# A change to a kernel

A Trainium2 kernel in raw Bass. Each change is traced through the code before it is run; then its result is given, and at the end why.

## The inputs

From the reference program:

~~~python
kernel_name = 'mk_gnn_preln_d2_gnn_r32_54ad1f'
~~~

The reference program's inputs, by name, type and shape:

~~~text
x: float32 [3125, 128]
src: int32 [100000]
dst: int32 [100000]
edge_attr_64: float32 [100000, 64]
edge_weight: float32 [100000]
edge_weight_n2: float32 [100000]
L0_gnn_cond: float32 [2]
L0_gnn_U_W: float32 [3, 128, 322]
L0_gnn_U_b: float32 [3, 128]
L0_gnn_Wih: float32 [3, 384, 128]
L0_gnn_Whh: float32 [3, 384, 128]
L0_gnn_bih: float32 [3, 384]
L0_gnn_bhh: float32 [3, 384]
L1_gnn_decay_lam: float32 [1]
~~~

## The kernel

This version passes the check below. Parts that the changes do not touch are left out, as marked.

~~~python
import concourse.bass as bass
from concourse import mybir
from contextlib import ExitStack
N, E, F, FE = 3125, 100000, 128, 64
ROUNDS = 3
P = 128
HI = -(-N // P)
NP = HI * P
WD = 7
KEYS = WD * HI
WPB = 8
BD = WPB * WD
BCOLS = HI * BD
NBLK = -(-N // BD)
ND = NBLK * BD
NWIN = NBLK * WPB
QUAD = 4
STEP = 2
TAKE = STEP * P
WT = 4
WPT = NWIN // WT
NCH = -(-E // P)
CT = -(-NCH // P)
NCP = CT * P
FULLCH = E // P
REC = 5
NODST = 4095
BIG = 1024.0
NBODY = NBLK // 2
WPTURN = 2 * WPB
QPB = WPTURN // QUAD
GE = 512
GJ = GE // P
SETS = 4
ERING = 7
GROUP_AT = (5, 7, 8, 10, 11, 13, 14)
FURTHER_AT = 4
NG = NBODY * ERING
GT = 2
GPT = NG // GT
FULLG = E // GE
GTAIL = E - FULLG * GE
SW = 32
EA = FE + 1
HB = 7
HALF = HB * BD
NHALF = NBLK // HB
NSUP = NHALF // 2
EPS = 1e-5
assert NG == FULLG + 1 and TAKE >= KEYS
def build(nc, x, src, dst, edge_attr, dt_in, norm_in, cond, U_W, U_b, Wih, Whh, bih, bhh, lam, out):
    f32, bf16, i32 = mybir.dt.float32, mybir.dt.bfloat16, mybir.dt.int32
    f16 = mybir.dt.float16
    ALU, ACT, AX = mybir.AluOpType, mybir.ActivationFunctionType, mybir.AxisListType
    ctx = ExitStack()
    with ctx:
        def sb(name, shape, dt=f32):
            return ctx.enter_context(nc.sbuf_tensor(name, shape, dt))
        def pb(name, shape):
            return ctx.enter_context(nc.psum_tensor(name, shape, f32))
        def sem(name):
            return ctx.enter_context(nc.semaphore(name))
        mat_dram = nc.dram_tensor("mat_dram", [NBLK, 2, P, BCOLS], f32, kind="Internal").ap()
        rec_dram = nc.dram_tensor("rec_dram", [NCP * P, REC], f32, kind="Internal").ap()
        dst_dram = nc.dram_tensor("dst_dram", [NCP, P], i32, kind="Internal").ap()
        ident = sb("ident", [P, P])
        ones = sb("ones", [P, P])
        x_nat = sb("x_nat", [P, HI, F])
        h_nat = sb("h_nat", [P, HI, F])
        hT = sb("hT", [P, NP])
        degB = sb("degB", [P, ND])
        sumE = sb("sumE", [EA, ND + SW])
        stats = sb("stats", [P, HI, 6])
        mv = sb("mv", [P, HI, 2])
        rstd = sb("rstd", [P, HI])
        TABW = WPTURN + NWIN
        startTab = sb("startTab", [1, TABW], i32)
        furtherTab = sb("furtherTab", [1, TABW], i32)
        beforeTab = sb("beforeTab", [1, TABW], i32)
        grpFirst = sb("grpFirst", [1, NBODY, 8], i32)
        grpFurther = sb("grpFurther", [1, NG], i32)
        grpBefore = sb("grpBefore", [1, NG], i32)
        turnTab = sb("turnTab", [1, NBODY + 1], i32)
        iotaLo = sb("iotaLo", [P, P], f16)
        iotaKey = sb("iotaKey", [P, KEYS], f16)
        winBase = sb("winBase", [P, TABW])
        iotaS = sb("iotaS", [P, SW])
        further = sb("further", [P, N // SW + 1])
        dstG = sb("dstG", [P, NG, GJ])
        AREA = 2 * HB * BCOLS
        area = sb("area", [P, AREA])
        def carve(at, cols, dt=f32):
            v = area[:, at:at + cols]
            return v if dt == f32 else v.bitcast(dt)
        ROW = CT * P
        def take_rows(at, dt=f32, t=CT, e=P):
            return carve(at, t * e, dt).rearrange("p (t e) -> p t e", t=t)
        rowDst, rowSrc, rowHi, rowLoI = (take_rows(n * ROW, i32) for n in range(4))
# ... lines 99 to 110 left out
        m1 = sb("m1", [P, NCP])
        cLess = sb("cLess", [P, NCP])
        cPlus = sb("cPlus", [P, NCP])
        chMM = sb("chMM", [P, 2, CT])
        gMM = sb("gMM", [P, 2, GT])
        winLo = sb("winLo", [P, WT])
        winHi = sb("winHi", [P, WT])
        loHi = sb("loHi", [P, 2, WT])
        rowIdx = sb("rowIdx", [P, 2, WT], i32)
        posLH = sb("posLH", [P, 2, WT])
        colTab = sb("colTab", [P, 2, WT])
        colInt = sb("colInt", [P, WT], i32)
        rowTab = sb("rowTab", [1, 4, NWIN])
        zrow = sb("zrow", [1, NWIN])
        lamB = sb("lamB", [P, 1])
        lamN = sb("lamN", [P, 1])
        condB = sb("condB", [P, 2])
        mscale = sb("mscale", [P, HI])
        at = 0
        def take(cols, dt=f32):
            nonlocal at
            v = carve(at, cols, dt)
            at += cols
            return v
        hot = [[take(STEP * P // 2, bf16).rearrange("p (j c) -> p j c", j=STEP) for _ in range(4)] for _ in range(SETS)]
        KP = KEYS + 1
        key = [take(STEP * KP // 2, bf16).rearrange("p (j c) -> p j c", j=STEP) for _ in range(SETS)]
        xhot = [take(P // 2, bf16) for _ in range(4)]
        xkey = take(KP // 2, bf16)
        stage = [take(4 * BCOLS).rearrange("p (c m s d) -> p c m s d", c=2, m=2, s=HI) for _ in range(2)]
# ... lines 141 to 145 left out
        xrec = take(REC)
        xkeyrel = take(1)
        assert at <= AREA
        ebuf = sb("ebuf", [P, ERING, GJ, EA])
        at = 0
# ... lines 151 to 165 left out
        bank = [pb(f"bank{i}", [P, 512]) for i in range(8)]
        psWin, psE, psXC, psXW = bank[0:4], bank[4:6], bank[6], bank[7]
# ... lines 168 to 210 left out
        xhot_ready = sem("xhot_ready")
        xhot_used = sem("xhot_used")
        xrec_in = sem("xrec_in")
        xkeyrel_ready = sem("xkeyrel_ready")
        x_added = sem("x_added")
# ... lines 216 to 218 left out
        win_out = sem("win_out")
# ... lines 220 to 242 left out
        AHEAD = 2
        NTB = -(-HI // 4)
        MOST = NCH * WPTURN + ERING * (N // SW)
        def batch(b):
            return 4 * b, min(4, HI - 4 * b)
        def wait(eng, s, v):
            if not (isinstance(v, int) and v <= 0):
                eng.wait_ge(s, v)
        def entry_regs(eng, name):
            return [eng.alloc_register(f"{name}_entry{n}") for n in range(QUAD)]
        def read4(eng, regs, row, most):
            eng.load(regs, row)
            return [eng.snap(g, min_val=0, max_val=most) for g in regs]
        block = ctx.enter_context(nc.Block())
        @block.sync
        def _(sp):
# ... lines 259 to 273 left out
            sp.dma_start(rowG[k:k + 1, 1, 0:GTAIL],
                         dst[FULLG * GE:E].rearrange("(p e) -> p e", p=1)).then_inc(rows_in, 16)
            sp.dma_start(lamB[:, :], lam.rearrange("(o c) -> o c", o=1).broadcast_to([P, 1])).then_inc(small_in, 16)
            sp.dma_start(condB[:, :], cond.rearrange("(o c) -> o c", o=1).broadcast_to([P, 2])).then_inc(small_in, 16)
            sp.wait_ge(xpad_ready, 1)
            sp.dma_start(x_nat[:, 0:HI - 1, :],
                         x[0:(HI - 1) * P, :].rearrange("(t p) f -> p t f", p=P)).then_inc(x_in, 16)
            sp.dma_start(x_nat[0:N - (HI - 1) * P, HI - 1, :], x[(HI - 1) * P:N, :]).then_inc(x_in, 16)
            sp.wait_ge(rows_in, 15 * 16)
            sp.dma_start(dst_dram.rearrange("(t p) e -> p t e", p=P), rowDst).then_inc(dst_stored, 16)
            def load_group(g, r, partitions=P):
                sp.dma_start(ebuf[0:partitions, r, :, 0:FE],
                             edge_attr[bass.ds(g * GE, partitions * GJ), :].rearrange("(p j) f -> p j f", j=GJ)
                             ).then_inc(e_in[r], 16)
# ... lines 288 to 294 left out
            def load_records(i, k):
                starts = read4(sp, regs, startTab[0:1, bass.ds(i * WPTURN + (WPTURN + k * QUAD), QUAD)], E + 2 * P)
                for v in range(QUAD):
                    sp.dma_start(recs[:, k * QUAD + v, :, :].rearrange("p j f -> p (j f)"),
                                 rec_dram[bass.ds(starts[v], TAKE), :].rearrange("(p j) f -> p (j f)", j=STEP)
                                 ).then_inc(rec_in[k], 16)
            sp.wait_ge(rec_stored, 16)
            sp.wait_ge(tables_ready, 1)
            for k in range(QPB):
                load_records(0, k)
            def further_records(i):
                any_further = sp.value_load(turnTab[0:1, bass.ds(i, 1)], min_val=0, max_val=MOST)
                with sp.If(any_further > 0):
                    for v in range(WPTURN):
                        w = i * WPTURN + v
                        nx = sp.value_load(furtherTab[0:1, bass.ds(w, 1)], min_val=0, max_val=NCH)
                        with sp.If(nx > 0):
                            xb = sp.value_load(beforeTab[0:1, bass.ds(w, 1)], min_val=0, max_val=NCH * NWIN)
                            e0 = sp.value_load(startTab[0:1, bass.ds(w, 1)], min_val=0, max_val=E)
                            with sp.Fori(0, nx) as n:
                                sp.wait_ge(xhot_used, xb + n + AHEAD)
                                at = nc.s_assert_within(e0 + n * P + TAKE, 0, NCP * P - P)
                                sp.dma_start(xrec, rec_dram[bass.ds(at, P), :]).then_inc(xrec_in, 16)
            def store_turn(i, parity):
                sp.wait_ge(win_out, i * WPTURN + (WPTURN + SETS))
                sp.wait_ge(turn_ready, i + 2)
                b = i * 2 if isinstance(i, int) else nc.s_assert_within(i * 2, 0, NBLK - 2)
                sp.dma_start(mat_dram[bass.ds(b, 2), :, :, :].rearrange("o m p n -> p (o m) n"),
                             stage[parity].rearrange("p c m s d -> p (c m) (s d)")).then_inc(stored, 16)
            def turn(i, parity, partitions, first=None):
                further_records(i)
                for k in range(QPB):
                    if k == 1 and first is not None:
                        with sp.If(first > 0):
                            store_turn(i - 1, 1 - parity)
# ... lines 330 to 345 left out
            store_turn(NBODY - 1, 1)
            sp.wait_ge(stored, 16 * (NBODY + 2))
            sp.wait_ge(win_done, NWIN + SETS)
            sp.wait_ge(e_added, NG + AHEAD)
            def load_weights(k):
                sp.dma_start(unat, U_W[k, :, :]).then_inc(w_in, 16)
                sp.dma_start(ihnat, Wih[k, :, :].rearrange("(g a) b -> a g b", a=P)).then_inc(w_in, 16)
                sp.dma_start(hhnat, Whh[k, :, :].rearrange("(g a) b -> a g b", a=P)).then_inc(w_in, 16)
                sp.dma_start(bnat[:, 0:1], U_b[k, :].rearrange("(a o) -> a o", o=1)).then_inc(w_in, 16)
                sp.dma_start(bnat[:, 1:4], bih[k, :].rearrange("(g a) -> a g", a=P), allow_slow_non_contiguous=True).then_inc(w_in, 16)
                sp.dma_start(bnat[:, 4:7], bhh[k, :].rearrange("(g a) -> a g", a=P), allow_slow_non_contiguous=True).then_inc(w_in, 16)
            def load_half(m, j, J, c):
                wait(sp, prod_done, J - 1)
                sp.dma_start(strm[c].rearrange("p b s d -> p b (s d)"),
                             mat_dram[bass.ds(j * HB, HB), m, :, :].rearrange("b p n -> p b n")
                             ).then_inc(strm_in[c], 16)
            load_weights(0)
            for k in range(ROUNDS + 1):
# ... lines 364 to 366 left out
                if 0 < k < ROUNDS:
                    sp.wait_ge(h_ready, k * NHALF + AHEAD)
                    load_weights(k)
                with sp.Fori(1, NSUP) as i:
# ... lines 371 to 382 left out
        def _(pool):
            def iota(out_ap, pattern, base=0, channel=0):
                return nc.gpsimd.iota(out_ap, pattern=pattern, base=base, channel_multiplier=channel,
                                      allow_small_or_imprecise_dtypes=True)
            nc.gpsimd.memset(x_nat[:, HI - 1, :], 0.0).then_inc(xpad_ready, 1)
            nc.gpsimd.memset(ident[:, :], 0.0).then_inc(const_ready, 1)
            nc.gpsimd.memset(ebuf[:, :, :, :], 1.0).then_inc(const_ready, 1)
# ... lines 390 to 413 left out
            def per_row(w, j0, j1, f):
                return recs[:, w, j0:j1, f:f + 1].broadcast_to([P, j1 - j0, P])
# ... lines 416 to 423 left out
        def _(act):
# ... lines 425 to 438 left out
            def norm_apply(n):
                act.wait_ge(scale_ready, n)
                for t in range(HI):
                    nc.scalar.activation(h_nat[:, t, :], x_nat[:, t, :], ACT.Relu, bias=mscale[:, t:t + 1],
                                         scale=rstd[:, t:t + 1]).then_inc(norm_ready, 1)
# ... lines 444 to 448 left out
            def window_out(i, parity, u):
                w, s, d = i * WPTURN + u, u % SETS, u % WPB * WD
                if u == 0:
                    act.wait_ge(stored, i * 16 + 16)
                act.wait_ge(win_done, w + (1 + SETS))
                nc.scalar.copy(stage[parity][:, u // WPB, :, :, d:d + WD],
                               psWin[s][:, 0:2 * KEYS].rearrange("p (m d s) -> p m s d", m=2, s=HI)).then_inc(win_out, 1)
# ... lines 456 to 481 left out
            def product_out(J, c):
                act.wait_ge(prod_done, J + 1)
                nc.scalar.copy(agg0[c][:, :], psP[c][:, 0:HALF]).then_inc(prod_out, 1)
            def message_out(J, c):
                act.wait_ge(msg_done, J + 1)
                nc.scalar.copy(agg[c][:, :], psM[:, 0:HALF]).then_inc(agg_ready, 1)
            def gates(J, c):
                act.wait_ge(gates_done, J + 1)
                nc.scalar.activation(gate[:, 0, :], psR[:, 0:HALF], ACT.Sigmoid, bias=brz[:, 0:1])
                nc.scalar.activation(gate[:, 1, :], psZ[:, 0:HALF], ACT.Sigmoid, bias=brz[:, 1:2]).then_inc(rz_ready, 1)
                act.wait_ge(cand_in, J + 1)
                nc.scalar.activation(gate[:, 2, :], gate[:, 3, :], ACT.Tanh, bias=bnat[:, 3:4]).then_inc(cand_ready, 1)
            for k in range(ROUNDS):
# ... lines 495 to 498 left out
                J = k * NHALF
# ... lines 500 to 525 left out
        def _(dve):
            steps = [0]
            def link(ins):
                steps[0] += 1
                ins.then_inc(step_done, 1)
                dve.wait_ge(step_done, steps[0])
# ... lines 532 to 541 left out
            dve.wait_ge(lam_ready, 1)
            nc.vector.tensor_scalar(lamN[:, :], lamN[:, :], -1.0, None, ALU.mult).then_inc(lam_ready, 1)
            dve.wait_ge(rows_in, 15 * 16)
            nc.vector.tensor_reduce(chMM[:, 0, :], rowDst, AX.X, ALU.min)
# ... lines 546 to 549 left out
            def diagonal(n, value, size):
                wait(dve, diag_spread, n - 1)
                nc.vector.tensor_scalar(diag[0:size, n % 2, 0:size], ident[0:size, 0:size], value, None,
                                        ALU.mult).then_inc(diag_ready, 1)
            for k in range(2):
                for t in range(CT):
# ... lines 556 to 559 left out
            for q in range(3):
                nc.vector.tensor_copy(wbf[q], rowW).then_inc(part_ready, 1)
                if q == 0:
                    nc.vector.scalar_tensor_tensor(rowRec[:, :, :, 1], rowDst, float(HI), rowHi, ALU.mult,
                                                   ALU.add).then_inc(key_ready, 1)
                if q < 2:
                    dve.wait_ge(part_ready, q + 1)
                    link(nc.vector.tensor_tensor(rowW, rowW, wbf[q], ALU.subtract))
            for k, dest in enumerate((chMinB, chMaxB)):
                dve.wait_ge(diag_spread, CT * (k + 1))
                nc.vector.tensor_copy(dest[:, 0:512], bank[2 * k][:, :])
                nc.vector.tensor_copy(dest[:, 512:NCP], bank[2 * k + 1][:, 0:NCP - 512]).then_inc(spread_out, 1)
            dve.wait_ge(spread_out, 2)
            dve.wait_ge(const_ready, 4)
            W, C = slice(0, WPT), slice(0, NCH)
# ... lines 575 to 593 left out
            def norm_stats(n):
                for t in range(HI):
                    last = nc.vector.bn_stats(stats[:, t, :], x_nat[:, t, :])
                link(last)
                for t in range(HI):
                    last = nc.vector.bn_aggr(mv[:, t, :], stats[:, t, :])
                link(last)
                nc.vector.tensor_scalar(mv[:, :, 1], mv[:, :, 1], EPS, None, ALU.add).then_inc(var_ready, 1)
                dve.wait_ge(std_ready, n)
                link(nc.vector.reciprocal(rstd[:, :], rstd[:, :]))
                nc.vector.scalar_tensor_tensor(mscale[:, :], mv[:, :, 0], -1.0, rstd[:, :], ALU.mult,
                                               ALU.mult).then_inc(scale_ready, 1)
            dve.wait_ge(x_in, 32)
            norm_stats(1)
# ... lines 608 to 624 left out
            link(nc.vector.tensor_reduce(posLH[W, :, :], rel[W], AX.X, ALU.max))
            link(nc.vector.tensor_scalar(posLH[W, 0, :], posLH[W, 0, :], -1.0, BIG, ALU.mult, ALU.add))
            link(nc.vector.tensor_scalar(posLH[W, 0, :], posLH[W, 0, :], float(P), None, ALU.min))
            link(nc.vector.scalar_tensor_tensor(posLH[W, :, :], loHi[W, :, :], float(P), posLH[W, :, :],
                                                ALU.mult, ALU.add))
            nc.vector.tensor_copy(colTab[W, 0, :], posLH[W, 0, :])
            link(nc.vector.tensor_tensor(posLH[W, 1, :], posLH[W, 1, :], posLH[W, 0, :], ALU.subtract))
            link(nc.vector.tensor_scalar(posLH[W, 1, :], posLH[W, 1, :], float(P - 1 - TAKE), 0.0, ALU.add, ALU.max))
            link(nc.vector.tensor_copy(colInt[W, :], posLH[W, 1, :]))
            link(nc.vector.tensor_single_scalar(colInt[W, :], colInt[W, :], 7, ALU.arith_shift_right))
            nc.vector.tensor_copy(colTab[W, 1, :], colInt[W, :]).then_inc(lohi_ready, 1)
            dve.wait_ge(lohi_turned, 1)
            R = [rowTab[:, n, :] for n in range(4)]
            nc.vector.tensor_copy(startTab[:, WPTURN:TABW], bank[0][0:1, 0:NWIN])
            nc.vector.tensor_copy(R[1], bank[1][0:1, 0:NWIN])
            nc.vector.tensor_copy(R[0][:, 0:NG], bank[2][0:1, 0:NG])
            link(nc.vector.tensor_copy(R[3][:, 0:NG], bank[2][0:1, NG:2 * NG]))
            nc.vector.tensor_copy(furtherTab[:, WPTURN:TABW], R[1])
            winSum, turnSum = R[3][:, NG:NG + NBODY], R[3][:, NG + NBODY:NG + 2 * NBODY + 1]
            for tab in (startTab, furtherTab, beforeTab):
                nc.vector.memset(tab[:, 0:WPTURN], 0)
            nc.vector.memset(turnSum[:, NBODY:NBODY + 1], 0.0)
            nc.vector.tensor_reduce(winSum, R[1].rearrange("p (i w) -> p i w", w=WPTURN), AX.X, ALU.add)
            link(nc.vector.tensor_tensor_scan(R[2], R[1], zrow[:, :], 0.0, ALU.add, ALU.add))
            link(nc.vector.tensor_tensor(beforeTab[:, WPTURN:TABW], R[2], R[1], ALU.subtract))
            G = [rowTab[:, n, 0:NG] for n in range(4)]
            nc.vector.memset(grpFirst[:, :, ERING:8], 0)
            nc.vector.tensor_copy(grpFirst[:, :, 0:ERING], G[0].rearrange("p (b r) -> p b r", r=ERING))
            link(nc.vector.tensor_tensor(grpFurther[:, :], G[3], G[0], ALU.subtract))
            link(nc.vector.tensor_single_scalar(grpFurther[:, :], grpFurther[:, :], 5, ALU.arith_shift_right))
            link(nc.vector.tensor_copy(G[1], grpFurther[:, :]))
            nc.vector.tensor_reduce(turnSum[:, 0:NBODY], G[1].rearrange("p (b r) -> p b r", r=ERING), AX.X, ALU.add)
            link(nc.vector.tensor_tensor_scan(G[2], G[1], zrow[:, 0:NG], 0.0, ALU.add, ALU.add))
            link(nc.vector.tensor_tensor(turnSum[:, 1:NBODY + 1], turnSum[:, 1:NBODY + 1], winSum, ALU.add))
            nc.vector.tensor_copy(turnTab[:, :], turnSum)
            nc.vector.tensor_tensor(grpBefore[:, :], G[2], G[1], ALU.subtract).then_inc(tables_ready, 1)
            def rows_of(ap):
                return ap.rearrange("p (j o) -> p j o", o=1).broadcast_to([P, GJ, SW])
            along = iotaS[:, :].rearrange("p (o c) -> p o c", o=1).broadcast_to([P, GJ, SW])
            def quad_keys(i, k):
                dve.wait_ge(rec_in[k], i * (QUAD * 16) + QUAD * 16)
                sl = slice(k * QUAD, (k + 1) * QUAD)
                base = winBase[:, bass.ds(i * WPTURN + (WPTURN + k * QUAD), QUAD)]
                nc.vector.tensor_tensor(keyrel[:, sl, :], recs[:, sl, :, 1],
                                        base.rearrange("p (w o) -> p w o", o=1).broadcast_to([P, QUAD, STEP]),
                                        ALU.subtract).then_inc(keyrel_ready, 1)
                dve.wait_ge(keyrel_ready, i * QPB + (k + 1))
            def window_hot(i, u):
                w, s = i * WPTURN + u, u % SETS
                dve.wait_ge(win_done, w + 1)
                for j in range(STEP):
                    last = nc.vector.tensor_scalar(hot[s][0][:, j, :], iotaLo[:, :], recs[:, u, j, 0:1], None,
                                                   ALU.is_equal)
                last.then_inc(hot0_ready, 1)
                nc.vector.tensor_scalar(hot[s][1][:, 1, :], iotaLo[:, :], recs[:, u, 1, 0:1], recs[:, u, 1, 2:3],
                                        ALU.is_equal, ALU.mult)
                for j in range(STEP):
                    last = nc.vector.tensor_scalar(key[s][:, j, 0:KEYS], iotaKey[:, :], keyrel[:, u, j:j + 1], None,
                                                   ALU.is_equal)
                last.then_inc(hot1_ready, 1)
            def further_edges(i, parity):
                for u in range(WPTURN):
                    w, c, d = i * WPTURN + u, u // WPB, u % WPB * WD
                    nx = dve.value_load(furtherTab[0:1, bass.ds(w, 1)], min_val=0, max_val=NCH)
                    with dve.If(nx > 0):
                        xb = dve.value_load(beforeTab[0:1, bass.ds(w, 1)], min_val=0, max_val=NCH * NWIN)
                        with dve.Fori(0, nx) as n:
                            dve.wait_ge(xrec_in, (xb + n) * 16 + 16)
                            nc.vector.tensor_tensor(xkeyrel, xrec[:, 1:2], winBase[:, bass.ds(w, 1)],
                                                    ALU.subtract).then_inc(xkeyrel_ready, 1)
                            dve.wait_ge(xkeyrel_ready, xb + n + 1)
                            nc.vector.tensor_scalar(xhot[0], iotaLo[:, :], xrec[:, 0:1], None, ALU.is_equal)
                            for q in range(3):
                                nc.vector.tensor_scalar(xhot[q + 1], iotaLo[:, :], xrec[:, 0:1],
                                                        xrec[:, 2 + q:3 + q], ALU.is_equal, ALU.mult)
                            nc.vector.tensor_scalar(xkey[:, 0:KEYS], iotaKey[:, :], xkeyrel, None,
                                                    ALU.is_equal).then_inc(xhot_ready, 1)
                            dve.wait_ge(xhot_used, xb + n + 1 + AHEAD)
                            dve.wait_ge(win_out, i * WPTURN + SETS)
                            for m, ps in enumerate((psXC, psXW)):
                                part = stage[parity][:, c, m, :, d:d + WD]
                                last = nc.vector.tensor_tensor(
                                    part, part, ps[:, 0:KEYS].rearrange("p (d s) -> p s d", s=HI), ALU.add)
                            last.then_inc(x_added, 1)
                            dve.wait_ge(x_added, xb + n + 1)
            def group_rel(g):
                return dstG[:, bass.ds(g, 1), :].rearrange("p o j -> p (o j)")
            def further_groups(i):
                for r in range(ERING):
                    g = i * ERING + r
                    nx = dve.value_load(grpFurther[0:1, bass.ds(g, 1)], min_val=0, max_val=N // SW)
                    with dve.If(nx > 0):
                        xb = dve.value_load(grpBefore[0:1, bass.ds(g, 1)], min_val=0, max_val=NG * (N // SW))
                        d0 = dve.value_load(grpFirst[0:1, bass.ds(i, 1), r:r + 1], min_val=0, max_val=N - 1)
                        with dve.Fori(0, nx) as n:
                            nc.vector.tensor_scalar(exrel, group_rel(g), further[:, bass.ds(n, 1)], None,
                                                    ALU.add).then_inc(exrel_ready, 1)
                            dve.wait_ge(exrel_ready, xb + n + 1)
                            nc.vector.tensor_tensor(exhot, along, rows_of(exrel),
                                                    ALU.is_equal).then_inc(exhot_ready, 1)
                            dve.wait_ge(ex_done, xb + n + 1)
                            dve.wait_ge(e_added, i * ERING + AHEAD)
                            dve.wait_ge(ex_added, xb + n + AHEAD)
                            cols = bass.ds(nc.s_assert_within(d0 + n * SW + SW, 0, N - 1), SW)
                            nc.vector.tensor_tensor(sumE[:, cols], sumE[:, cols], psXC[0:EA, 0:SW],
                                                    ALU.add).then_inc(ex_added, 1)
                            dve.wait_ge(ex_added, xb + n + 1 + AHEAD)
            def further_work(i, parity):
                any_further = dve.value_load(turnTab[0:1, bass.ds(i, 1)], min_val=0, max_val=MOST)
                with dve.If(any_further > 0):
                    further_edges(i, 1 - parity)
                    if not isinstance(i, int):
                        further_groups(i)
                dve.sem_inc(turn_ready, 1)
            def group_hot(i, r):
                nc.vector.tensor_tensor(ehot[r], along, rows_of(group_rel(i * ERING + r)),
                                        ALU.is_equal).then_inc(ehot_ready, 1)
            def group_add(i, r, d0):
                g = i * ERING + r
                dve.wait_ge(e_used, g + 1)
                dve.wait_ge(e_added, g + AHEAD)
                nc.vector.tensor_tensor(sumE[:, bass.ds(d0, SW)], sumE[:, bass.ds(d0, SW)],
                                        psE[r % 2][0:EA, r // 2 * SW:(r // 2 + 1) * SW], ALU.add).then_inc(e_added, 1)
            regs, held = entry_regs(dve, "dve"), {}
            dve.wait_ge(tables_ready, 1)
            dve.wait_ge(const_ready, 5)
            dve.wait_ge(rec_stored, 16)
            def turn(i, parity):
                for u in range(WPTURN):
                    if u % QUAD == 0:
                        quad_keys(i, u // QUAD)
                    if u % 8 == 1:
                        at = u // 8 * 4
                        first = read4(dve, regs, grpFirst[0:1, bass.ds(i, 1), at:at + 4], N - 1)
                        held.update({at + n: first[n] for n in range(4)})
                    window_hot(i, u)
# ... lines 761 to 772 left out
            def weights(k):
                dve.wait_ge(w_in, 16 * 6 * (k + 1))
                nc.vector.tensor_copy(eaw[:, 0:FE], unat[:, 2 * F:2 * F + FE])
                nc.vector.tensor_tensor(brz[:, 0:2], bnat[:, 1:3], bnat[:, 4:6], ALU.add)
                link(nc.vector.scalar_tensor_tensor(cbv[:, 0:1], condB[:, 0:1], unat[:, 2 * F + FE:2 * F + FE + 1],
                                                    bnat[:, 0:1], ALU.mult, ALU.add))
                nc.vector.scalar_tensor_tensor(eaw[:, FE:FE + 1], condB[:, 1:2], unat[:, 2 * F + FE + 1:2 * F + FE + 2],
                                               cbv[:, 0:1], ALU.mult, ALU.add).then_inc(w_prep, 1)
            def times_degree(j, J, c):
                wait(dve, msg_done, J - 1)
                cols = bass.ds(j * HALF, HALF)
                nc.vector.tensor_tensor(hdeg[c][:, :], hT[:, cols], degB[:, cols], ALU.mult).then_inc(hdeg_ready, 1)
            def update(j, J):
                cols = bass.ds(j * HALF, HALF)
                dve.wait_ge(rz_ready, J + 1)
                nc.vector.scalar_tensor_tensor(gate[:, 3, :], psH[:, 0:HALF], bnat[:, 6:7], gate[:, 0, :],
                                               ALU.add, ALU.mult).then_inc(gru_step, 1)
                dve.wait_ge(gru_step, J * 3 + 1)
                nc.vector.tensor_tensor(gate[:, 3, :], gate[:, 3, :], psI[:, 0:HALF], ALU.add).then_inc(cand_in, 1)
                dve.wait_ge(cand_ready, J + 1)
                nc.vector.tensor_tensor(gate[:, 3, :], hT[:, cols], gate[:, 2, :], ALU.subtract).then_inc(gru_step, 1)
                dve.wait_ge(gru_step, J * 3 + 2)
                nc.vector.tensor_tensor(gate[:, 3, :], gate[:, 3, :], gate[:, 1, :], ALU.mult).then_inc(gru_step, 1)
                dve.wait_ge(gru_step, J * 3 + 3)
                nc.vector.tensor_tensor(hT[:, cols], gate[:, 2, :], gate[:, 3, :], ALU.add).then_inc(h_ready, 1)
            dve.wait_ge(deg_out, NHALF)
            for k in range(ROUNDS):
                weights(k)
                J = k * NHALF
                dve.wait_ge(h_ready, J + AHEAD)
                times_degree(0, J, 0)
                times_degree(1, J + 1, 1)
# ... lines 805 to 811 left out
            for b in range(NTB):
                t0, n = batch(b)
                dve.wait_ge(t_done, NTB * (ROUNDS + 0) + b + 1)
                last = nc.vector.tensor_tensor(x_nat[:, t0:t0 + n, :], x_nat[:, t0:t0 + n, :],
                                               bank[6 + b % 2][:, 0:n * P].rearrange("p (t f) -> p t f", f=F),
                                               ALU.add).then_inc(t_out, 1)
            dve.wait_ge(t_out, NTB * (ROUNDS + 1))
            norm_stats(2)
            for b in range(NTB):
                t0, n = batch(b)
                dve.wait_ge(t_done, NTB * (ROUNDS + 1) + b + 1)
                nc.vector.tensor_tensor(h_nat[:, t0:t0 + n, :], x_nat[:, t0:t0 + n, :],
                                        bank[6 + b % 2][:, 0:n * P].rearrange("p (t f) -> p t f", f=F),
                                        ALU.add).then_inc(res_ready, 1)
        @block.tensor
        def _(pe):
# ... lines 828 to 830 left out
            for k in range(2):
                for t in range(CT):
                    n = k * CT + t
                    pe.wait_ge(diag_ready, n + 1)
                    nc.tensor.matmul(bank[2 * k + t // 4][:, t % 4 * P:(t % 4 + 1) * P], ones[:, :],
                                     diag[:, n % 2, :], start=True, stop=True).then_inc(diag_spread, 1)
            for t in range(GT):
                pe.wait_ge(diag_ready, 2 * CT + t + 1)
                nc.tensor.matmul(bank[4][:, t * GPT:(t + 1) * GPT], ones[0:GPT, :],
                                 diag[0:GPT, (2 * CT + t) % 2, 0:GPT], start=True, stop=True).then_inc(diag_spread, 1)
            for j in range(GJ):
                for t in range(GT):
# ... lines 843 to 854 left out
            def turn_tiles(source, n0):
                for b in range(NTB):
                    t0, n = batch(b)
                    if b >= 2:
                        pe.wait_ge(res_ready if n0 > NTB * ROUNDS else t_out,
                                   b - 1 if n0 > NTB * ROUNDS else n0 + b - 1)
                    for t in range(n):
                        last = nc.tensor.transpose(bank[6 + b % 2][:, t * P:(t + 1) * P], source(t0 + t), ident[:, :])
                    last.then_inc(t_done, 1)
            pe.wait_ge(norm_ready, HI)
            turn_tiles(lambda t: h_nat[:, t, :], 0)
            pe.wait_ge(tables_ready, 1)
            pe.wait_ge(t_out, NTB)
            def further_edges(i):
                for u in range(WPTURN):
                    w = i * WPTURN + u
                    nx = pe.value_load(furtherTab[0:1, bass.ds(w, 1)], min_val=0, max_val=NCH)
                    with pe.If(nx > 0):
                        xb = pe.value_load(beforeTab[0:1, bass.ds(w, 1)], min_val=0, max_val=NCH * NWIN)
                        with pe.Fori(0, nx) as n:
                            pe.wait_ge(xhot_ready, xb + n + 1)
                            nc.tensor.matmul(psXC[:, 0:KEYS], xhot[0], xkey[:, 0:KEYS], start=True, stop=True)
                            for q in range(3):
                                last = nc.tensor.matmul(psXW[:, 0:KEYS], xhot[q + 1], xkey[:, 0:KEYS],
                                                        start=q == 0, stop=q == 2)
                            last.then_inc(xhot_used, 1)
            def window(i, u):
                w, s = i * WPTURN + u, u % SETS
                pe.wait_ge(hot1_ready, w + 1)
                pe.wait_ge(win_out, w + 1)
                for j in range(STEP):
                    nc.tensor.matmul(psWin[s][:, 0:KEYS], hot[s][0][:, j, :], key[s][:, j, 0:KEYS],
                                     start=j == 0, stop=j == STEP - 1)
                pe.wait_ge(hot2_ready, w + 1)
                pe.wait_ge(hot3_ready, w + 1)
                for j in range(STEP):
                    for q in range(3):
                        last = nc.tensor.matmul(psWin[s][:, KEYS:2 * KEYS], hot[s][q + 1][:, j, :], key[s][:, j, 0:KEYS],
                                                start=j == 0 and q == 0, stop=j == STEP - 1 and q == 2)
                last.then_inc(win_done, 1)
            def further_groups(i):
                for r in range(ERING):
                    g = i * ERING + r
                    nx = pe.value_load(grpFurther[0:1, bass.ds(g, 1)], min_val=0, max_val=N // SW)
                    with pe.If(nx > 0):
                        xb = pe.value_load(grpBefore[0:1, bass.ds(g, 1)], min_val=0, max_val=NG * (N // SW))
                        with pe.Fori(0, nx) as n:
                            pe.wait_ge(e_in[r], i * 16 + 16)
                            pe.wait_ge(exhot_ready, xb + n + 1)
                            for j in range(GJ):
                                last = nc.tensor.matmul(psXC[0:EA, 0:SW], ebuf[:, r, j, :], exhot[:, j, :],
                                                        start=j == 0, stop=j == GJ - 1)
                            last.then_inc(ex_done, 1)
            def further_work(i):
                any_further = pe.value_load(turnTab[0:1, bass.ds(i, 1)], min_val=0, max_val=MOST)
                with pe.If(any_further > 0):
                    further_edges(i)
                    if not isinstance(i, int):
                        further_groups(i)
            def group(i, r):
                g = i * ERING + r
                pe.wait_ge(e_in[r], i * 16 + 16)
                pe.wait_ge(ehot_ready, g + 1)
                pe.wait_ge(e_added, g - 1 + AHEAD)
                for j in range(GJ):
                    last = nc.tensor.matmul(psE[r % 2][0:EA, r // 2 * SW:(r // 2 + 1) * SW], ebuf[:, r, j, :],
                                            ehot[r][:, j, :], start=j == 0, stop=j == GJ - 1)
                last.then_inc(e_used, 1)
# ... lines 923 to 929 left out
            further_work(NBODY)
            pe.wait_ge(e_added, NG + AHEAD)
            for j in range(NHALF):
                if j >= 2:
                    pe.wait_ge(deg_out, j - 1)
                nc.tensor.matmul(bank[6 + j % 2][:, 0:HALF], ones[FE:FE + 1, :],
                                 sumE[FE:FE + 1, j * HALF:(j + 1) * HALF], start=True, stop=True).then_inc(deg_spread, 1)
            pe.wait_ge(deg_out, NHALF)
            pe.wait_ge(win_out, NWIN + SETS)
            def product(J, c):
                pe.wait_ge(strm_in[c], 8 * (J - c) + 16)
                wait(pe, prod_out, J - 1)
                for s in range(HI):
                    last = nc.tensor.matmul(psP[c][:, 0:HALF], h_nat[:, s, :], strm[c][:, :, s, :],
                                            start=s == 0, stop=s == HI - 1)
                last.then_inc(prod_done, 1)
            def message(j, J, c):
                pe.wait_ge(prod_out, J + 1)
                pe.wait_ge(hdeg_ready, J + 1)
                wait(pe, agg_ready, J)
                nc.tensor.matmul(psM[:, 0:HALF], wts[:, 1, :], agg0[c][:, :], start=True, stop=False)
                nc.tensor.matmul(psM[:, 0:HALF], wts[:, 0, :], hdeg[c][:, :], start=False, stop=False)
                nc.tensor.matmul(psM[:, 0:HALF], wts[0:EA, 2, :], sumE[0:EA, bass.ds(j * HALF, HALF)],
                                 start=False, stop=True).then_inc(msg_done, 1)
            def gru(j, J, c):
                pe.wait_ge(agg_ready, J + 1)
                pe.wait_ge(h_ready, J + AHEAD)
                cols = bass.ds(j * HALF, HALF)
                for g, ps in ((0, psR), (1, psZ)):
                    nc.tensor.matmul(ps[:, 0:HALF], wts[:, 3 + g, :], agg[c][:, :], start=True, stop=False)
                    nc.tensor.matmul(ps[:, 0:HALF], wts[:, 6 + g, :], hT[:, cols], start=False, stop=True)
                nc.tensor.matmul(psI[:, 0:HALF], wts[:, 5, :], agg[c][:, :], start=True, stop=True)
                nc.tensor.matmul(psH[:, 0:HALF], wts[:, 8, :], hT[:, cols], start=True, stop=True).then_inc(gates_done, 1)
            for k in range(ROUNDS):
                pe.wait_ge(w_prep, k + 1)
                wait(pe, t_out, NTB * (k + 1))
                pe.wait_ge(h_ready, k * NHALF + AHEAD)
                raw = [unat[:, 0:F], unat[:, F:2 * F], eaw[:, :]] + [ihnat[:, g, :] for g in range(3)] + \
                      [hhnat[:, g, :] for g in range(3)]
# ... lines 969 to 972 left out
                J = k * NHALF
# ... lines 974 to 989 left out
            J = ROUNDS * NHALF
# ... lines 991 to 996 left out
_ORDER = ["x", "src", "dst", "edge_attr_64", "edge_weight", "edge_weight_n2", "L0_gnn_cond", "L0_gnn_U_W", "L0_gnn_U_b",
          "L0_gnn_Wih", "L0_gnn_Whh", "L0_gnn_bih", "L0_gnn_bhh", "L1_gnn_decay_lam"]
def kernel(**inputs):
# ... lines 1000 to 1004 left out
    for name in _ORDER:
        a = np.ascontiguousarray(inputs[name])
        arrays[f"in_{name}"] = a
        args.append(nc.dram_tensor(f"in_{name}", a.shape, mybir.dt.from_np(a.dtype), kind="ExternalInput").ap())
    out = nc.dram_tensor("out", (N, F), mybir.dt.float32, kind="ExternalOutput").ap()
# ... lines 1010 to 1013 left out
~~~

## The check

Each version is built for the chip and then run in the instruction-level simulator with its race detector on. The run must end, and the outputs must be finite and agree with the reference within bounds. A version can fail by a data race, a semaphore race, a deadlock, NaN or inf, wrong values, a read of memory that it has not written, or a refusal by the build. The simulator fills memory that was never written with NaN and refuses most reads of bytes that still belong to an earlier tile.

## Change 1, to the kernel above

~~~diff
--- before.py
+++ after.py
@@ -77,6 +77,7 @@
         startTab = sb("startTab", [1, TABW], i32)
         furtherTab = sb("furtherTab", [1, TABW], i32)
         beforeTab = sb("beforeTab", [1, TABW], i32)
+        spanTab = sb("spanTab", [1, NBODY + 1, 4], i32)
         grpFirst = sb("grpFirst", [1, NBODY, 8], i32)
         grpFurther = sb("grpFurther", [1, NG], i32)
         grpBefore = sb("grpBefore", [1, NG], i32)
@@ -120,7 +121,8 @@
         posLH = sb("posLH", [P, 2, WT])
         colTab = sb("colTab", [P, 2, WT])
         colInt = sb("colInt", [P, WT], i32)
-        rowTab = sb("rowTab", [1, 4, NWIN])
+        rowTab = sb("rowTab", [1, 5, NWIN])
+        spanF = sb("spanF", [1, 2 * NBLK])
         zrow = sb("zrow", [1, NWIN])
         lamB = sb("lamB", [P, 1])
         lamN = sb("lamN", [P, 1])
@@ -305,10 +307,11 @@
             def further_records(i):
                 any_further = sp.value_load(turnTab[0:1, bass.ds(i, 1)], min_val=0, max_val=MOST)
                 with sp.If(any_further > 0):
-                    for v in range(WPTURN):
-                        w = i * WPTURN + v
-                        nx = sp.value_load(furtherTab[0:1, bass.ds(w, 1)], min_val=0, max_val=NCH)
-                        with sp.If(nx > 0):
+                    span = read4(sp, regs, spanTab[0:1, bass.ds(i, 1), :], WPB)
+                    for c in range(2):
+                        with sp.Fori(span[2 * c], span[2 * c + 1]) as v:
+                            w = i * WPTURN + c * WPB + v
+                            nx = sp.value_load(furtherTab[0:1, bass.ds(w, 1)], min_val=0, max_val=NCH)
                             xb = sp.value_load(beforeTab[0:1, bass.ds(w, 1)], min_val=0, max_val=NCH * NWIN)
                             e0 = sp.value_load(startTab[0:1, bass.ds(w, 1)], min_val=0, max_val=E)
                             with sp.Fori(0, nx) as n:
@@ -634,10 +637,11 @@
             link(nc.vector.tensor_single_scalar(colInt[W, :], colInt[W, :], 7, ALU.arith_shift_right))
             nc.vector.tensor_copy(colTab[W, 1, :], colInt[W, :]).then_inc(lohi_ready, 1)
             dve.wait_ge(lohi_turned, 1)
-            R = [rowTab[:, n, :] for n in range(4)]
+            R = [rowTab[:, n, :] for n in range(5)]
+            G = [rowTab[:, n, 0:NG] for n in (4, 1, 2, 3)]
             nc.vector.tensor_copy(startTab[:, WPTURN:TABW], bank[0][0:1, 0:NWIN])
             nc.vector.tensor_copy(R[1], bank[1][0:1, 0:NWIN])
-            nc.vector.tensor_copy(R[0][:, 0:NG], bank[2][0:1, 0:NG])
+            nc.vector.tensor_copy(G[0], bank[2][0:1, 0:NG])
             link(nc.vector.tensor_copy(R[3][:, 0:NG], bank[2][0:1, NG:2 * NG]))
             nc.vector.tensor_copy(furtherTab[:, WPTURN:TABW], R[1])
             winSum, turnSum = R[3][:, NG:NG + NBODY], R[3][:, NG + NBODY:NG + 2 * NBODY + 1]
@@ -646,8 +650,18 @@
             nc.vector.memset(turnSum[:, NBODY:NBODY + 1], 0.0)
             nc.vector.tensor_reduce(winSum, R[1].rearrange("p (i w) -> p i w", w=WPTURN), AX.X, ALU.add)
             link(nc.vector.tensor_tensor_scan(R[2], R[1], zrow[:, :], 0.0, ALU.add, ALU.add))
+            some = rowTab[:, 0, :].rearrange("p (b v) -> p b v", v=WPB)
+            spans = spanF[:, :].rearrange("p (b k) -> p b k", k=2)
+            for k, factor in enumerate((cLess, cPlus)):
+                f = factor[0:1, 0:WPB].rearrange("p (o v) -> p o v", o=1).broadcast_to([1, NBLK, WPB])
+                link(nc.vector.scalar_tensor_tensor(some, R[1].rearrange("p (b v) -> p b v", v=WPB), 0.0, f,
+                                                    ALU.is_gt, ALU.mult))
+                link(nc.vector.tensor_reduce(spans[:, :, k], some, AX.X, ALU.max))
+            link(nc.vector.tensor_scalar(spans[:, :, 0], spans[:, :, 0], -1.0, BIG, ALU.mult, ALU.add))
+            link(nc.vector.tensor_tensor(spans[:, :, 0], spans[:, :, 0], spans[:, :, 1], ALU.min))
+            nc.vector.memset(spanTab[:, 0:1, :], 0)
+            nc.vector.tensor_copy(spanTab[:, 1:NBODY + 1, :], spanF[:, :].rearrange("p (i k) -> p i k", k=4))
             link(nc.vector.tensor_tensor(beforeTab[:, WPTURN:TABW], R[2], R[1], ALU.subtract))
-            G = [rowTab[:, n, 0:NG] for n in range(4)]
             nc.vector.memset(grpFirst[:, :, ERING:8], 0)
             nc.vector.tensor_copy(grpFirst[:, :, 0:ERING], G[0].rearrange("p (b r) -> p b r", r=ERING))
             link(nc.vector.tensor_tensor(grpFurther[:, :], G[3], G[0], ALU.subtract))
@@ -683,10 +697,11 @@
                                                    ALU.is_equal)
                 last.then_inc(hot1_ready, 1)
             def further_edges(i, parity):
-                for u in range(WPTURN):
-                    w, c, d = i * WPTURN + u, u // WPB, u % WPB * WD
-                    nx = dve.value_load(furtherTab[0:1, bass.ds(w, 1)], min_val=0, max_val=NCH)
-                    with dve.If(nx > 0):
+                span = read4(dve, span_regs, spanTab[0:1, bass.ds(i, 1), :], WPB)
+                for c in range(2):
+                    with dve.Fori(span[2 * c], span[2 * c + 1]) as v:
+                        w = i * WPTURN + c * WPB + v
+                        nx = dve.value_load(furtherTab[0:1, bass.ds(w, 1)], min_val=0, max_val=NCH)
                         xb = dve.value_load(beforeTab[0:1, bass.ds(w, 1)], min_val=0, max_val=NCH * NWIN)
                         with dve.Fori(0, nx) as n:
                             dve.wait_ge(xrec_in, (xb + n) * 16 + 16)
@@ -702,7 +717,7 @@
                             dve.wait_ge(xhot_used, xb + n + 1 + AHEAD)
                             dve.wait_ge(win_out, i * WPTURN + SETS)
                             for m, ps in enumerate((psXC, psXW)):
-                                part = stage[parity][:, c, m, :, d:d + WD]
+                                part = stage[parity][:, c, m, :, bass.ds(v * WD, WD)]
                                 last = nc.vector.tensor_tensor(
                                     part, part, ps[:, 0:KEYS].rearrange("p (d s) -> p s d", s=HI), ALU.add)
                             last.then_inc(x_added, 1)
@@ -745,7 +760,7 @@
                 dve.wait_ge(e_added, g + AHEAD)
                 nc.vector.tensor_tensor(sumE[:, bass.ds(d0, SW)], sumE[:, bass.ds(d0, SW)],
                                         psE[r % 2][0:EA, r // 2 * SW:(r // 2 + 1) * SW], ALU.add).then_inc(e_added, 1)
-            regs, held = entry_regs(dve, "dve"), {}
+            regs, held, span_regs = entry_regs(dve, "dve"), {}, entry_regs(dve, "dve_span")
             dve.wait_ge(tables_ready, 1)
             dve.wait_ge(const_ready, 5)
             dve.wait_ge(rec_stored, 16)
@@ -865,11 +880,13 @@
             turn_tiles(lambda t: h_nat[:, t, :], 0)
             pe.wait_ge(tables_ready, 1)
             pe.wait_ge(t_out, NTB)
+            regs = entry_regs(pe, "pe")
             def further_edges(i):
-                for u in range(WPTURN):
-                    w = i * WPTURN + u
-                    nx = pe.value_load(furtherTab[0:1, bass.ds(w, 1)], min_val=0, max_val=NCH)
-                    with pe.If(nx > 0):
+                span = read4(pe, regs, spanTab[0:1, bass.ds(i, 1), :], WPB)
+                for c in range(2):
+                    with pe.Fori(span[2 * c], span[2 * c + 1]) as v:
+                        w = i * WPTURN + c * WPB + v
+                        nx = pe.value_load(furtherTab[0:1, bass.ds(w, 1)], min_val=0, max_val=NCH)
                         xb = pe.value_load(beforeTab[0:1, bass.ds(w, 1)], min_val=0, max_val=NCH * NWIN)
                         with pe.Fori(0, nx) as n:
                             pe.wait_ge(xhot_ready, xb + n + 1)
~~~

### Trace

**Step 1: inventory.**
- Hunk 1 adds `spanTab`, `[1, NBODY + 1, 4]` i32.
- Hunk 2 widens `rowTab` to five rows and adds `spanF`, `[1, 2 * NBLK]` f32.
- Hunk 3: SP's `further_records` replaces sixteen static tests by a `read4` of a span and two `Fori(start, end)` loops. The `If(nx > 0)` guard goes.
- Hunk 4 moves `G[0]` to row 4.
- Hunk 5 computes spans from `R[1]`, `cLess` and `cPlus` into `spanF`, then `spanTab`.
- Hunk 6 gives DVE's `further_edges` the same loops. Hunk 7 makes the `stage` slice `bass.ds(v * WD, WD)`.
- Hunk 8 adds `span_regs` on DVE. Hunk 9 adds `regs` and the same loops on PE.
- No semaphore is added. No wait or increment is removed.

**Step 2: numbers.** HI = 25, KEYS = 175, BD = 56, BCOLS = 1400, NBLK = 56, NWIN = 448, NBODY = 28, WPTURN = 16, NG = 196, TABW = 464. `spanTab` is 29 × 4 entries (464 bytes), `spanF` 112 entries (448 bytes), and the extra row 1792 bytes, so growth is 2704 bytes per partition. The Trainium skill's SBUF page gives about 208 KiB usable. Printed tensors come to roughly 181 KiB, but allocations in left-out lines prevent a total, so no space fault can be stated.

**Step 3: does row 4 keep the group data intact?** Before, `G[0]` was `R[0][0:NG]`. Now `nc.vector.tensor_copy(G[0], bank[2]...)` writes row 4, and `grpFirst` and `grpFurther` read it there. `G[1]`, `G[2]`, `G[3]` remain rows 1, 2, 3. Row 0 is free for `some`, which spans all 448 columns. Leaving `G[0]` in row 0 would have let `some` overwrite it; the tuple `(4, 1, 2, 3)` prevents that. Row 3 uses columns up to 196 + 57 = 253, untouched by `some`.

**Step 4: is `R[1]` still the window count when the spans read it?** It is copied from `bank[1]`, and the next `link` drains behind it. `G[1]` overwrites its first 196 columns only at `link(nc.vector.tensor_copy(G[1], grpFurther[:, :]))`, after the span block and after `beforeTab`. Both readers are linked ahead of it.

**Step 5: chain of the span block.** The VectorE page warns that a same-engine read-after-write needs a semaphore. Pass k = 0: `some` is written under `link`, and the reduce reads it and is linked. Pass k = 1 rewrites `some` after the first reduce completed. The two following operations on `spans[:, :, 0]` are both linked. The copy into `spanTab` reads finished `spanF`. All 112 entries of `spanF` are written: k = 0 the even ones, k = 1 the odd ones.

**Step 6: shapes.** `R[1]` becomes `[1, 56, 8]`; `f` is `[1, 1, 8]` broadcast to `[1, 56, 8]`; the reduce gives `[1, 56]` at step 2. Row `i` of `spanF` viewed with k = 4 is (start, end) of block 2i, then of block 2i + 1. The target `spanTab[:, 1:29, :]` is `[1, 28, 4]`. Every operand is in SBUF on partition 0, so the different-quadrant case does not arise.

**Step 7: values of `cLess` and `cPlus`.** Their fill is left out. Existing code recovers a low position as `-1.0 * max + BIG`, consistent with `cLess[c] = BIG - c`; the count `(high - low + P - 1 - TAKE) >> 7` is a ceiling if high is exclusive, consistent with `cPlus[c] = c + 1`. Suppose windows 2 and 5 of a block have further work. Max of BIG − c is 1022, giving 2; max of c + 1 is 6. The loop covers 2..5. With no work both maxima are 0, the first entry becomes 1024, and `ALU.min` with 0 gives (0, 0). A last window gives (7, 8). All are exact in f32 and in i32.

**Step 8: turn offset.** `furtherTab` starts real windows at column 16, so `further_records(i)` handles turn i − 1. `spanTab` row i holds the same turn, and row 0 is zeros. For i = 1, c = 1, v = 7, `w` = 16 + 8 + 7 = 31, matching real window 15. For i = 28, `w` ends at 463 < 464, and row 28 is the last row of `spanTab`. The old `c = u // WPB` and `d = u % WPB * WD` equal the new `c` and `v * WD`.

**Step 9: publication.** `spanTab` is written before several links and before the instruction carrying `tables_ready`. SP, DVE and PE each have `wait_ge(tables_ready, 1)` before their turns. No reader precedes the table.

**Step 10: what of zero-count windows inside a span?** With windows 2 and 5 active, v = 3 and 4 now reach `Fori(0, nx)` with nx = 0. The former guard is gone. An inactive half-turn also reaches `Fori(0, 0)`. If the loop tests before its body, nothing is done. If it tested afterwards, SP would issue a surplus DMA and the counts would drift. No printed line fixes this builder behaviour; it remains the largest open risk, not an established failure.

**Step 11: semaphore accounting.** For active windows `xb` is still the prefix count. SP waits `xhot_used >= xb + n + AHEAD`, DVE waits `xrec_in >= (xb + n) * 16 + 16`, PE waits `xhot_ready >= xb + n + 1`. The three engines traverse c, v, n in the same order from the same table. Zero-count windows add nothing to `xb`, so the values continue without gaps.

**Step 12: register lifetime.** SP reuses `regs`, but its span loops finish before `load_records` reloads them. DVE has separate `span_regs`, so `held` group starts do not share its registers. PE's set has no other printed user. `read4` snaps all values. The left-out parts of `turn` cannot be checked for live values, and a register limit is not given.

**Step 13: bounds of `v`.** The end is snapped with maximum 8, so v is at most 7 and `ds(v * 7, 7)` ends at 56, the width of `stage`. A builder bound that admitted v = 8 would reject 63. An exclusive end makes that unnecessary. The dynamic offset is a free-axis offset, legal for a VectorE operand.

**Step 14: stage access order.** `wait_ge(win_out, i * WPTURN + SETS)` remains before the in-place add, `x_added` remains after it, and `turn_ready` still gates `store_turn`. The changed slice addresses exactly the former columns.

**Step 15: weighing.** No printed line yields a fault. The riskiest new access is the dynamic `stage` slice under a data-driven span; its range is closed by `read4(..., WPB)` and its ordering by the retained `win_out` and `x_added` waits. Empty-loop semantics, bound inference and register use leave some doubt. The forecast is a pass.

Verdict before the run: it passes the check (chance of passing: 80 in 100).

### Result

The version failed with a data race.

~~~text
RaceCondition: Single-core race (core 0)
WRITE(area) without proper synchronization with prior op WRITE(area) that updates xrec_in to 16, but this WRITE only waited on xrec_in >= 0. Both are SDMA packets (numbered per (queue, engine) ring, over the whole run, in the order their producers registered them): prior is packets on HWDGE queue of SP (qSPDynamicHW) engines 0,1,2,3,4,5,6,7,8,9,10,11,12,13,14,15 (#91 on engine 0); current is packets on HWDGE queue of SP (qSPDynamicHW) engines 0,1,2,3,4,5,6,7,8,9,10,11,12,13,14,15 (#92 on engine 0): same ring (engine 0), but no packet from #91 up to (not including) #92 carries DMB or WB, and a  [cut]
Prior Instruction I-305 :  SP DMACopy out=[dt.float32@area_set+15516:[[19600, 128], [1, 5]], R64[SP_bcreg0_lo:SP_bcreg0_hi]] in=[dt.float32@rec_dram_set:R[SP_tmp_303][[5, 128], [1, 5]], R64[SP_bcreg0_lo:SP_bcreg0_hi]] queue=qSPDynamicHW mode=Copy oob_is_err=True cce_op=AluOpType.bypass single_packet=False ant_dge_precooked=True  update:S[xrec_in]+=16
Current Instruction I-379 :  SP DMACopy out=[dt.float32@area_set+15516:[[19600, 128], [1, 5]], R64[SP_bcreg0_lo:SP_bcreg0_hi]] in=[dt.float32@rec_dram_set:R[SP_tmp_377][[5, 128], [1, 5]], R64[SP_bcreg0_lo:SP_bcreg0_hi]] queue=qSPDynamicHW mode=Copy oob_is_err=True cce_op=AluOpType.bypass single_packet=False ant_dge_precooked=True  update:S[xrec_in]+=16
~~~

## Trying a fix

Step 10 names this fault as its open risk. I-305 and I-379 likely fill `xrec` under one `xb` of 0: the surplus transfer takes `xrec_in` to 16, and the next never waits for it. All three engines need guards on both loops, since empty spans and empty windows alike start them.

~~~diff
--- before.py
+++ after.py
@@ -310,10 +310,10 @@
                     span = read4(sp, regs, spanTab[0:1, bass.ds(i, 1), :], WPB)
                     for c in range(2):
-                        with sp.Fori(span[2 * c], span[2 * c + 1]) as v:
+                        with sp.If(span[2 * c + 1] > 0), sp.Fori(span[2 * c], span[2 * c + 1]) as v:
                             w = i * WPTURN + c * WPB + v
                             nx = sp.value_load(furtherTab[0:1, bass.ds(w, 1)], min_val=0, max_val=NCH)
                             xb = sp.value_load(beforeTab[0:1, bass.ds(w, 1)], min_val=0, max_val=NCH * NWIN)
                             e0 = sp.value_load(startTab[0:1, bass.ds(w, 1)], min_val=0, max_val=E)
-                            with sp.Fori(0, nx) as n:
+                            with sp.If(nx > 0), sp.Fori(0, nx) as n:
                                 sp.wait_ge(xhot_used, xb + n + AHEAD)
                                 at = nc.s_assert_within(e0 + n * P + TAKE, 0, NCP * P - P)
@@ -700,9 +700,9 @@
                 span = read4(dve, span_regs, spanTab[0:1, bass.ds(i, 1), :], WPB)
                 for c in range(2):
-                    with dve.Fori(span[2 * c], span[2 * c + 1]) as v:
+                    with dve.If(span[2 * c + 1] > 0), dve.Fori(span[2 * c], span[2 * c + 1]) as v:
                         w = i * WPTURN + c * WPB + v
                         nx = dve.value_load(furtherTab[0:1, bass.ds(w, 1)], min_val=0, max_val=NCH)
                         xb = dve.value_load(beforeTab[0:1, bass.ds(w, 1)], min_val=0, max_val=NCH * NWIN)
-                        with dve.Fori(0, nx) as n:
+                        with dve.If(nx > 0), dve.Fori(0, nx) as n:
                             dve.wait_ge(xrec_in, (xb + n) * 16 + 16)
                             nc.vector.tensor_tensor(xkeyrel, xrec[:, 1:2], winBase[:, bass.ds(w, 1)],
@@ -885,9 +885,9 @@
                 span = read4(pe, regs, spanTab[0:1, bass.ds(i, 1), :], WPB)
                 for c in range(2):
-                    with pe.Fori(span[2 * c], span[2 * c + 1]) as v:
+                    with pe.If(span[2 * c + 1] > 0), pe.Fori(span[2 * c], span[2 * c + 1]) as v:
                         w = i * WPTURN + c * WPB + v
                         nx = pe.value_load(furtherTab[0:1, bass.ds(w, 1)], min_val=0, max_val=NCH)
                         xb = pe.value_load(beforeTab[0:1, bass.ds(w, 1)], min_val=0, max_val=NCH * NWIN)
-                        with pe.Fori(0, nx) as n:
+                        with pe.If(nx > 0), pe.Fori(0, nx) as n:
                             pe.wait_ge(xhot_ready, xb + n + 1)
                             nc.tensor.matmul(psXC[:, 0:KEYS], xhot[0], xkey[:, 0:KEYS], start=True, stop=True)
~~~

An empty half has end 0 and a non-empty one an end of at least 1, so the outer guard admits only real spans. The inner guard skips windows without further chunks, and each `xb + n` then occurs once, ordered through `xhot_used`. The remaining risks are the extra branches' registers, the left-out fill of `cLess` and `cPlus`, and a fault in the dynamic `stage` slice that the race hid. A pass is the likelier outcome. Chance of passing: 82 in 100.

The patched version passed the check.

The pass bears out the loop rule. No run tested a guard alone, so "need guards on both loops" is unproven: the inner guard would turn the single pass of an empty half into a no-op, if the loop then ends. The patch, not run on a chip, cures the fault, gives up no overlap and keeps the span loops. An empty half has end 0 for any finite fill of `cPlus`, since every product is then 0; that a non-empty half has an end of at least 1 rests on that fill, which is left out.

## Why change 1 failed

`Fori` with a runtime bound runs its body once even when its range is empty. No skill page is needed for this rule: it is read from the message with the code, and the pass bears it out, since guards that only skip empty loops would change nothing if those loops were skipped anyway. Before the change, `If(nx > 0)` stood around each inner loop, and the outer loop was static. A chip would be harmed (not run): the DMA page says a shared queue does not order two DMAs' writes, and surplus increments let DVE pass its `xhot_used` wait early.

The trace in hindsight. Step 10 reached the place and wrote "If it tested afterwards, SP would issue a surplus DMA and the counts would drift." It then set this aside as builder behaviour that no line fixes.

The printed code leaned the other way. Every `Fori(0, nx)` of the passing kernel, in `further_records`, in both `further_edges` and in both `further_groups`, stands under `If(nx > 0)`. Such a guard adds little if an empty loop is skipped, and change 1 removed it in three places.

Step 11 then assumed the skip: "Zero-count windows add nothing to `xb`, so the values continue without gaps." `xb` indeed stays, but a body that runs anyway still increments the semaphores.

Step 15 named the dynamic `stage` slice as the riskiest access, although step 10 had called the empty loop the largest open risk. Its "No printed line yields a fault" passed over the removed guards, which the patched version puts back around the inner loops.

To carry over. When a change removes an `If(count > 0)` around a raw `Fori` with a runtime bound, or adds a `Fori` whose span can be empty, trace one body pass at count zero and compare its waits and increments with the prefix counts.
